# A change to a kernel

A Trainium2 kernel in raw Bass for eight cores. Each change is traced through the code before it is run; then its result is given, and at the end why.

## The inputs

From the reference program:

~~~python
kernel_name = 'mk_dlrm_tower_d1_rec_r8_fe93c4'
~~~

The reference program's inputs, by name, type and shape, before any split over the cores:

~~~text
dense_ctx: float32 [2048, 16]
ids: int32 [2048, 27]
tbl_0: float32 [1000, 128]
tbl_1: float32 [1250, 128]
tbl_2: float32 [1000, 128]
tbl_3: float32 [1000, 128]
tbl_4: float32 [12500, 128]
tbl_5: float32 [1250, 128]
tbl_6: float32 [1000, 128]
tbl_7: float32 [1000, 128]
tbl_8: float32 [12500, 128]
tbl_9: float32 [125000, 128]
tbl_10: float32 [12500, 128]
tbl_11: float32 [1000, 128]
tbl_12: float32 [1000, 128]
tbl_13: float32 [12500, 128]
tbl_14: float32 [12500, 128]
tbl_15: float32 [12500, 128]
tbl_16: float32 [1250, 128]
tbl_17: float32 [12500, 128]
tbl_18: float32 [1000, 128]
tbl_19: float32 [12500, 128]
tbl_20: float32 [1000, 128]
tbl_21: float32 [1000, 128]
tbl_22: float32 [1000, 128]
tbl_23: float32 [1000, 128]
tbl_24: float32 [12500, 128]
tbl_25: float32 [1000, 128]
tbl_26: float32 [1000, 128]
W_top1: float32 [367, 512]
b_top1: float32 [512]
W_top2: float32 [512, 256]
b_top2: float32 [256]
W_top3: float32 [256, 1]
~~~

## The kernel

This version passes the check below.

~~~python
from contextlib import ExitStack
import numpy as np
import concourse.bass as bass
from concourse import mybir
F32 = mybir.dt.float32
F32R = mybir.dt.float32r
I32 = mybir.dt.int32
ALU = mybir.AluOpType
ACT = mybir.ActivationFunctionType
P = 128
CORES = 8
BATCH = 2048
B = BATCH // CORES
HALVES = B // P
F = 27
D = 128
CTX = 16
H1, H2 = 512, 256
PAIRS = F * (F - 1) // 2
ROWS = 1000
CHUNKS = -(-ROWS // P)
ONE_HOT = (0, 2, 3, 6, 11, 12, 20, 21, 22, 23, 25, 26)
UNIT = 2
HOT_UNITS = len(ONE_HOT) // UNIT
RAW_SLOTS = 4
SPLIT_SLOTS = 4
HOT_SLOTS = 3
ACT_CHUNKS = (0, 2, 2, 1, 2, 2)
GATHERED = tuple(f for f in range(F) if f not in ONE_HOT)
SIZES = (4, 4, 4, 3)
assert sum(SIZES) == len(GATHERED)
ROW_ORDER = [(h, k) for h in range(HALVES) for k in range(len(SIZES))]
ROW_UNITS = [GATHERED[sum(SIZES[:k]):sum(SIZES[:k + 1])] for k in range(len(SIZES))]
COLUMNS = ONE_HOT + GATHERED
FS = 32
J = 4
DUPS = FS - F
COPIES = ((0, 32, 10, 0, 4), (1, 32, 14, 0, 4), (2, 32, 18, 0, 4), (3, F, 22, 0, 4))
OVER = ((2, 21, 5, 3, 1), (3, 21, 6, 0, 4), (0, 10, 21, 0, 4), (1, DUPS, 1, 0, 4), (2, 10, 25, 0, 2))
CTX_Q = 3
CTX_ROWS = slice(32 * CTX_Q + F, 32 * CTX_Q + FS)
CTX_J = J
CTX_PAD = DUPS * CTX_J - CTX
STRIP = P // 4
GROUPS = 8
BANKS = 8
X_BANKS = (0, 1)
GRAM_BANKS = (range(4, 8), range(0, 4))
L1_BANKS = (4, 5, 4, 5)
L2_BANKS = ((6, 7), (0, 1))
Y_BANK = 2
assert GROUPS * len(GRAM_BANKS[0]) == STRIP
ACT_SAMPLES = (0, 1)
DVE_SAMPLES = (2, 3)
T1 = H1 // P
T2 = H2 // P
W3_AT = T1 * H2
B1_AT = W3_AT + T2
B2_AT = B1_AT + T1
REST = B2_AT + T2
WHOLE_UNITS = 1
WHOLE = WHOLE_UNITS * UNIT
assert WHOLE <= RAW_SLOTS
FILLS = (("hot", 0), ("hot", 1), ("row", 0, 0), ("hot", 2), ("row", 0, 1), ("row", 0, 2), ("hot", 3),
         ("row", 0, 3), ("hot", 4), ("row", 1, 0), ("hot", 5), ("row", 1, 1), ("row", 1, 2), ("row", 1, 3))
def fills_of(h):
    return 1 + max(i for i, s in enumerate(FILLS) if s[0] == "hot" or s[1] <= h)
def build(nc, ids, hot_ids, ctx_t, tables, hot_tables, w1z, rest, out):
    ctx = ExitStack()
    with ctx:
        def sb(name, shape, dt=F32):
            return ctx.enter_context(nc.sbuf_tensor(name, shape, dt))
        def psum(name, shape):
            return ctx.enter_context(nc.psum_tensor(name, shape, F32))
        def sem(name):
            return ctx.enter_context(nc.semaphore(name))
        ident = sb("ident", [P, P])
        row_of = sb("row_of", [P, CHUNKS])
        minus_row = sb("minus_row", [P, CHUNKS])
        ids_sb = sb("ids_sb", [P, HALVES, F], I32)
        hot_ids_sb = sb("hot_ids_sb", [P, HOT_UNITS, UNIT * B], I32)
        raw = sb("raw", [P, RAW_SLOTS, CHUNKS * D])
        tab_hi = sb("tab_hi", [P, SPLIT_SLOTS, CHUNKS * D], F32R)
        tab_lo = sb("tab_lo", [P, SPLIT_SLOTS, CHUNKS * D], F32R)
        one_hot = sb("one_hot", [P, HOT_SLOTS, CHUNKS, UNIT * B], F32R)
        rows = sb("rows", [P, HALVES, len(GATHERED), D])
        x = sb("x", [P, B, FS])
        z = sb("z", [P, J, B])
        w1 = sb("w1", [P, J, H1])
        rest_sb = sb("rest_sb", [P, REST])
        h1 = sb("h1", [P, T1, B])
        h2 = sb("h2", [P, T2, B])
        y = sb("y", [1, B])
        banks = psum("banks", [P, BANKS, 512])
        y_ps = banks[0:1, Y_BANK, 0:B]
        def w2(k, c):
            return rest_sb[:, k * H2 + c * P:k * H2 + (c + 1) * P]
        def w3(c):
            return rest_sb[:, W3_AT + c:W3_AT + c + 1]
        def b1(t):
            return rest_sb[:, B1_AT + t:B1_AT + t + 1]
        def b2(c):
            return rest_sb[:, B2_AT + c:B2_AT + c + 1]
        ids_loaded = sem("ids_loaded")
        hot_ids_loaded = [sem(f"hot_ids_loaded{u}") for u in range(HOT_UNITS)]
        raw_loaded = [sem(f"raw_loaded{i}") for i in range(RAW_SLOTS)]
        w1_loaded = sem("w1_loaded")
        rest_loaded = sem("rest_loaded")
        ctx_loaded = sem("ctx_loaded")
        gathered = [[sem(f"gathered{h}_{k}") for k in range(len(SIZES))] for h in range(HALVES)]
        stored = sem("stored")
        ident_zero = sem("ident_zero")
        ident_done = sem("ident_done")
        row_done = sem("row_done")
        x_dups_done = sem("x_dups_done")
        oh_ready = sem("oh_ready")
        oh_act_ready = sem("oh_act_ready")
        distance_done = sem("distance_done")
        minus_row_done = sem("minus_row_done")
        hot_done = sem("hot_done")
        tab_hi_done = sem("tab_hi_done")
        tab_lo_done = sem("tab_lo_done")
        transposed = sem("transposed")
        x_out = sem("x_out")
        gram_ready = sem("gram_ready")
        z_under_act = sem("z_under_act")
        z_under_dve = sem("z_under_dve")
        z_act = sem("z_act")
        z_dve = sem("z_dve")
        l1_ready = sem("l1_ready")
        relu1_act = sem("relu1_act")
        relu1_dve = sem("relu1_dve")
        l2_ready = sem("l2_ready")
        relu2_act = sem("relu2_act")
        relu2_dve = sem("relu2_dve")
        y_ready = sem("y_ready")
        y_done = sem("y_done")
        def half(h):
            return slice(h * P, (h + 1) * P)
        def copy_pairs(engine, copy, h, samples, under, signal):
            src = banks[:, GRAM_BANKS[h][0]:GRAM_BANKS[h][-1] + 1, 0:GROUPS * 2 * F].rearrange(
                "p a (g e m) -> p e m a g", e=2, m=F)
            dst = z[:, :, half(h)].rearrange("p j (s a g) -> p s j a g", s=4, g=GROUPS)
            def place(s, rect):
                q, rows, column, j, n = rect
                return copy(dst[32 * q:32 * q + rows, s, j:j + n],
                            src[32 * s:32 * s + rows, s % 2, column:column + n])
            engine.wait_ge(gram_ready, h + 1)
            for s in samples:
                for rect in COPIES:
                    last = place(s, rect)
                last.then_inc(under, 1)
            for n, s in enumerate(samples):
                engine.wait_ge(under, len(samples) * h + n + 1)
                for rect in OVER:
                    last = place(s, rect)
            last.then_inc(signal, 1)
        block = ctx.enter_context(nc.Block())
        @block.sync
        def _(sp):
            def load_hot_ids(u):
                sp.dma_start(hot_ids_sb[:, u, :],
                             hot_ids[u:u + 1, :].to_broadcast([P, UNIT * B])).then_inc(hot_ids_loaded[u], 16)
            def load_table(i):
                before = i - RAW_SLOTS
                if 0 <= before < WHOLE:
                    sp.wait_ge(hot_done, before + 1)
                elif before >= 0:
                    sp.wait_ge(tab_lo_done, before - WHOLE + 1)
                sp.dma_start(raw[:, i % RAW_SLOTS, :], hot_tables[i, :, :]).then_inc(raw_loaded[i % RAW_SLOTS], 16)
            sp.dma_start(ids_sb[:, :, :], ids.rearrange("(h p) f -> p h f", p=P)).then_inc(ids_loaded, 16)
            load_hot_ids(0)
            for i in range(RAW_SLOTS):
                load_table(i)
                load_hot_ids(i + 1)
            load_hot_ids(5)
            sp.dma_start(z[CTX_ROWS, 0:CTX_J, :], ctx_t.rearrange("(r j) b -> r j b", j=CTX_J)).then_inc(ctx_loaded, 16)
            for i in range(RAW_SLOTS, len(ONE_HOT)):
                load_table(i)
            sp.dma_start(w1[:, :, :], w1z).then_inc(w1_loaded, 16)
            sp.dma_start(rest_sb[:, :], rest).then_inc(rest_loaded, 16)
            sp.wait_ge(y_done, 1)
            sp.dma_start(out.rearrange("b o -> o b"), y[:, :]).then_inc(stored, 16)
            sp.wait_ge(stored, 16)
        @block.gpsimd
        def _(pool):
            pool.memset(ident[:, :], 0.0).then_inc(ident_zero, 1)
            pool.wait_ge(ident_zero, 1)
            pool.affine_select(out=ident[:, :], in_=ident[:, :], compare_op=ALU.not_equal, fill=1.0,
                               base=0, pattern=[[-1, P]], channel_multiplier=1).then_inc(ident_done, 1)
            pool.iota(row_of[:, :], pattern=[[1, CHUNKS]], base=0, channel_multiplier=CHUNKS,
                      allow_small_or_imprecise_dtypes=True).then_inc(row_done, 1)
            pool.wait_ge(ids_loaded, 16)
            for h, k in ROW_ORDER:
                for f in ROW_UNITS[k]:
                    pool.indirect_dma_start(
                        out=rows[:, h, GATHERED.index(f), :], out_offset=None, in_=tables[f][:, :],
                        in_offset=bass.IndirectOffsetOnAxis(ap=ids_sb[:, h, f:f + 1], axis=0),
                    ).then_inc(gathered[h][k], 16)
        @block.vector
        def _(dve):
            def compare(u, chunks):
                dve.wait_ge(hot_ids_loaded[u], 16)
                if u >= HOT_SLOTS:
                    dve.wait_ge(hot_done, UNIT * (u - HOT_SLOTS + 1))
                for c in chunks:
                    dve.tensor_scalar(one_hot[:, u % HOT_SLOTS, c, :], hot_ids_sb[:, u, :],
                                      row_of[:, c:c + 1], None, ALU.is_equal).then_inc(oh_ready, 1)
            def split_table(i):
                dve.wait_ge(tab_hi_done, i - WHOLE + 1)
                slot = (i - WHOLE) % SPLIT_SLOTS
                dve.tensor_tensor(tab_lo[:, slot, :], raw[:, i % RAW_SLOTS, :], tab_hi[:, slot, :].bitcast(F32),
                                  ALU.subtract).then_inc(tab_lo_done, 1)
            def copy_dups():
                dve.wait_ge(x_out, FILLS.index(("hot", (DUPS - 1) // UNIT)) + 1)
                dve.tensor_copy(x[:, :, F:FS], x[:, :, 0:DUPS]).then_inc(x_dups_done, 1)
            def copy_z(h):
                copy_pairs(dve, dve.tensor_copy, h, DVE_SAMPLES, z_under_dve, z_dve)
            def relu1(h, t):
                if (h, t) == (0, 1):
                    dve.wait_ge(rest_loaded, 16)
                dve.wait_ge(l1_ready, T1 * h + t + 1)
                dve.tensor_scalar(h1[:, t, half(h)], banks[:, L1_BANKS[t], 0:P], b1(t), 0.0,
                                  ALU.add, ALU.max).then_inc(relu1_dve, 1)
            def relu2(h):
                dve.wait_ge(l2_ready, h + 1)
                dve.tensor_scalar(h2[:, 1, half(h)], banks[:, L2_BANKS[h][1], 0:P], b2(1), 0.0,
                                  ALU.add, ALU.max).then_inc(relu2_dve, 1)
            dve.wait_ge(row_done, 1)
            compare(0, range(8))
            compare(1, range(6))
            compare(2, range(6))
            split_table(2)
            split_table(3)
            compare(3, range(5))
            split_table(4)
            compare(3, range(5, 7))
            split_table(5)
            split_table(6)
            split_table(7)
            compare(4, range(6))
            split_table(8)
            split_table(9)
            compare(5, range(6))
            split_table(10)
            split_table(11)
            copy_dups()
            copy_z(0)
            copy_z(1)
            relu1(0, 1)
            relu1(0, 3)
            relu2(0)
            relu1(1, 1)
            relu1(1, 3)
            relu2(1)
            dve.wait_ge(y_ready, HALVES)
            dve.tensor_copy(y[:, :].rearrange("o (h i s) -> o h s i", h=HALVES, s=4),
                            y_ps.rearrange("o (h s i) -> o h s i", h=HALVES, s=4)).then_inc(y_done, 1)
        @block.scalar
        def _(act):
            act.wait_ge(row_done, 1)
            act.activation(minus_row[:, :], row_of[:, :], ACT.Copy, scale=-1.0).then_inc(minus_row_done, 1)
            def compare(u):
                act.wait_ge(minus_row_done, 1)
                act.wait_ge(hot_ids_loaded[u], 16)
                if u >= HOT_SLOTS:
                    act.wait_ge(hot_done, UNIT * (u - HOT_SLOTS + 1))
                chunks = range(CHUNKS - ACT_CHUNKS[u], CHUNKS)
                for c in chunks:
                    act.activation(one_hot[:, u % HOT_SLOTS, c, :], hot_ids_sb[:, u, :], ACT.Abs,
                                   bias=minus_row[:, c:c + 1]).then_inc(distance_done, 1)
                for n, c in enumerate(chunks):
                    act.wait_ge(distance_done, sum(ACT_CHUNKS[:u]) + n + 1)
                    at = one_hot[:, u % HOT_SLOTS, c, :]
                    act.activation(at, at.bitcast(F32), ACT.Relu, bias=1.0, scale=-1.0).then_inc(oh_act_ready, 1)
            def split_table(i):
                act.wait_ge(raw_loaded[i % RAW_SLOTS], 16 * (i // RAW_SLOTS + 1))
                if i - WHOLE >= SPLIT_SLOTS:
                    act.wait_ge(hot_done, i - SPLIT_SLOTS + 1)
                act.copy(tab_hi[:, (i - WHOLE) % SPLIT_SLOTS, :], raw[:, i % RAW_SLOTS, :]).then_inc(tab_hi_done, 1)
            def copy_x(unit, s0, ns, at):
                c = COLUMNS.index(unit[0])
                act.copy(x[:, s0:s0 + ns, c:c + len(unit)],
                         banks[:, X_BANKS[at % len(X_BANKS)], 0:len(unit) * ns].rearrange("p (f b) -> p b f", b=ns)
                         ).then_inc(x_out, 1)
            def copy_hot(u):
                act.wait_ge(hot_done, UNIT * (u + 1))
                copy_x(ONE_HOT[UNIT * u:UNIT * u + UNIT], 0, B, FILLS.index(("hot", u)))
            def copy_rows(h, k):
                act.wait_ge(transposed, ROW_ORDER.index((h, k)) + 1)
                copy_x(ROW_UNITS[k], h * P, P, FILLS.index(("row", h, k)))
            def copy_z(h):
                copy_pairs(act, act.copy, h, ACT_SAMPLES, z_under_act, z_act)
            def relu1(h, t):
                if (h, t) == (0, 0):
                    act.wait_ge(rest_loaded, 16)
                act.wait_ge(l1_ready, T1 * h + t + 1)
                act.activation(h1[:, t, half(h)], banks[:, L1_BANKS[t], 0:P], ACT.Relu,
                               bias=b1(t)).then_inc(relu1_act, 1)
            def relu2(h):
                act.wait_ge(l2_ready, h + 1)
                act.activation(h2[:, 0, half(h)], banks[:, L2_BANKS[h][0], 0:P], ACT.Relu,
                               bias=b2(0)).then_inc(relu2_act, 1)
            compare(1)
            compare(2)
            split_table(2)
            split_table(3)
            copy_hot(0)
            compare(3)
            split_table(4)
            split_table(5)
            copy_hot(1)
            split_table(6)
            copy_rows(0, 0)
            split_table(7)
            copy_hot(2)
            copy_rows(0, 1)
            split_table(8)
            copy_rows(0, 2)
            split_table(9)
            compare(4)
            copy_hot(3)
            copy_rows(0, 3)
            split_table(10)
            split_table(11)
            compare(5)
            copy_hot(4)
            copy_rows(1, 0)
            copy_hot(5)
            copy_rows(1, 1)
            copy_rows(1, 2)
            copy_rows(1, 3)
            copy_z(0)
            copy_z(1)
            relu1(0, 0)
            relu1(0, 2)
            relu2(0)
            relu1(1, 0)
            relu1(1, 2)
            relu2(1)
        @block.tensor
        def _(pe):
            def bank_free(fill):
                at = FILLS.index(fill)
                if at >= len(X_BANKS):
                    pe.wait_ge(x_out, at - len(X_BANKS) + 1)
                return banks[:, X_BANKS[at % len(X_BANKS)], :]
            def hot_unit(u):
                dst = bank_free(("hot", u))
                whole = u < WHOLE_UNITS
                for i in range(UNIT):
                    table = UNIT * u + i
                    slot = (table - WHOLE) % SPLIT_SLOTS
                    if whole:
                        pe.wait_ge(raw_loaded[table], 16)
                        parts = [raw[:, table, :]]
                    else:
                        pe.wait_ge(tab_lo_done, table - WHOLE + 1)
                        parts = [tab_hi[:, slot, :], tab_lo[:, slot, :]]
                    for c in range(CHUNKS):
                        if i == 0:
                            own = CHUNKS - ACT_CHUNKS[u]
                            if c < own:
                                pe.wait_ge(oh_ready, CHUNKS * u - sum(ACT_CHUNKS[:u]) + c + 1)
                            else:
                                pe.wait_ge(oh_act_ready, sum(ACT_CHUNKS[:u]) + c - own + 1)
                        hot = one_hot[:, u % HOT_SLOTS, c, i * B:(i + 1) * B]
                        if whole:
                            hot = hot.bitcast(F32)
                        for n, part in enumerate(parts):
                            last = pe.matmul(dst[:, i * B:(i + 1) * B], part[:, c * D:(c + 1) * D], hot,
                                             start=(c == n == 0), stop=(c == CHUNKS - 1 and n == len(parts) - 1))
                    last.then_inc(hot_done, 1)
            def row_unit(h, k):
                dst = bank_free(("row", h, k))
                if (h, k) == (0, 0):
                    pe.wait_ge(ident_done, 1)
                pe.wait_ge(gathered[h][k], 16 * len(ROW_UNITS[k]))
                for i, f in enumerate(ROW_UNITS[k]):
                    last = pe.transpose(dst[:, i * P:(i + 1) * P], rows[:, h, GATHERED.index(f), :], ident[:, :])
                last.then_inc(transposed, 1)
            def gram(h):
                pe.wait_ge(x_out, fills_of(h))
                if h == 0:
                    pe.wait_ge(x_dups_done, 1)
                for i in range(STRIP):
                    bank, at = GRAM_BANKS[h][i // GROUPS], i % GROUPS * 2 * F
                    for s in (0, 2):
                        s0 = h * P + 4 * i + s
                        last = pe.matmul(banks[32 * s:32 * s + 2 * FS, bank, at:at + 2 * F],
                                         x[:, s0:s0 + 2, :].rearrange("p b f -> p (b f)"), x[:, s0:s0 + 2, 0:F],
                                         start=True, stop=True)
                last.then_inc(gram_ready, 1)
            def wait_relu1(h, t):
                pe.wait_ge(relu1_dve if t % 2 else relu1_act, T1 // 2 * h + t // 2 + 1)
            def layer1(h, t):
                if (h, t) == (0, 0):
                    pe.wait_ge(w1_loaded, 16)
                    pe.wait_ge(ctx_loaded, 16)
                if t == 0:
                    pe.wait_ge(z_act, h + 1)
                    pe.wait_ge(z_dve, h + 1)
                if L1_BANKS[t] in L1_BANKS[:t]:
                    wait_relu1(h, t - 2)
                dst = banks[:, L1_BANKS[t], 0:P]
                for j in range(J):
                    last = pe.matmul(dst, w1[:, j, t * P:(t + 1) * P], z[:, j, half(h)],
                                     start=(j == 0), stop=(j == J - 1))
                last.then_inc(l1_ready, 1)
            def layer2(h, t):
                if (h, t) == (0, 0):
                    pe.wait_ge(rest_loaded, 16)
                wait_relu1(h, t)
                for c in range(T2):
                    last = pe.matmul(banks[:, L2_BANKS[h][c], 0:P], w2(t, c), h1[:, t, half(h)],
                                     start=(t == 0), stop=(t == T1 - 1))
                if t == T1 - 1:
                    last.then_inc(l2_ready, 1)
            def layer3(h):
                for c, done in enumerate((relu2_act, relu2_dve)):
                    pe.wait_ge(done, h + 1)
                    last = pe.matmul(y_ps[:, half(h)], w3(c), h2[:, c, half(h)], start=(c == 0), stop=(c == T2 - 1))
                last.then_inc(y_ready, 1)
            hot_unit(0)
            hot_unit(1)
            row_unit(0, 0)
            hot_unit(2)
            row_unit(0, 1)
            row_unit(0, 2)
            hot_unit(3)
            row_unit(0, 3)
            hot_unit(4)
            row_unit(1, 0)
            hot_unit(5)
            row_unit(1, 1)
            row_unit(1, 2)
            row_unit(1, 3)
            gram(0)
            gram(1)
            layer1(0, 0)
            layer1(0, 1)
            layer2(0, 0)
            layer1(0, 2)
            layer2(0, 1)
            layer1(0, 3)
            layer2(0, 2)
            layer2(0, 3)
            layer1(1, 0)
            layer1(1, 1)
            layer3(0)
            layer2(1, 0)
            layer1(1, 2)
            layer2(1, 1)
            layer1(1, 3)
            layer2(1, 2)
            layer2(1, 3)
            layer3(1)
def w1_rows():
    column = np.full((4, FS, J), -1)
    for q, rows, first, j, n in COPIES + OVER:
        column[q, :rows, j:j + n] = range(first, first + n)
    unused = PAIRS + CTX
    at = np.full((4, FS, J), unused)
    met = set()
    for cell in np.ndindex(*column.shape):
        a, b = sorted((COLUMNS[cell[1] % F], COLUMNS[column[cell]]))
        if column[cell] >= 0 and a != b and (a, b) not in met:
            met.add((a, b))
            at[cell] = a * F - a * (a + 1) // 2 + b - a - 1
    at[CTX_Q, F:FS, 0:CTX_J] = (PAIRS + np.arange(CTX + CTX_PAD).clip(max=CTX)).reshape(-1, CTX_J)
    assert sorted(at[at != unused]) == [*range(unused)]
    return at.reshape(P, J)
def by_strip(a):
    return a.reshape(len(a), -1, STRIP, 4).swapaxes(2, 3).reshape(len(a), -1)
def by_partition(a):
    return a.reshape(-1, P, a.shape[-1]).transpose(1, 0, 2).reshape(P, -1)
def kernel(**inputs):
    import concourse.bacc as bacc
    from concourse.bass_utils import run_bass_kernel_spmd as run
    nc = bacc.Bacc("TRN2", target_bir_lowering=False, num_devices=CORES)
    arrays = [{} for _ in range(CORES)]
    def given(name, of_core):
        for core in range(CORES):
            arrays[core]["in_" + name] = of_core[core]
        a = of_core[0]
        return nc.dram_tensor("in_" + name, a.shape, mybir.dt.from_np(a.dtype), kind="ExternalInput").ap()
    def repeated(name, a):
        return given(name, [np.ascontiguousarray(a)] * CORES)
    def split(name, a, axis, shape):
        return given(name, [np.ascontiguousarray(part).reshape(shape) for part in np.split(a, CORES, axis)])
    ids = np.asarray(inputs["ids"])
    w1 = np.asarray(inputs["W_top1"])
    padded = np.concatenate([w1, np.zeros((1, H1), w1.dtype)])
    rest = np.concatenate([by_partition(np.asarray(a).reshape(-1, n)) for a, n in (
        (inputs["W_top2"], H2), (inputs["W_top3"], 1), (inputs["b_top1"], 1), (inputs["b_top2"], 1))], 1)
    hot = [np.asarray(inputs[f"tbl_{f}"]) for f in ONE_HOT]
    pad = np.zeros((P * CHUNKS - ROWS, D), hot[0].dtype)
    hot_tables = np.stack([np.concatenate([t, pad]).reshape(P, CHUNKS * D) for t in hot])
    args = [split("ids", ids, 0, (B, F)),
            split("hot_ids", ids.T[list(ONE_HOT)], 1, (HOT_UNITS, UNIT * B)),
            split("ctx_t", by_strip(np.pad(np.asarray(inputs["dense_ctx"]).T, ((0, CTX_PAD), (0, 0)))), 1,
                  (CTX + CTX_PAD, B)),
            {f: repeated(f"tbl_{f}", inputs[f"tbl_{f}"]) for f in GATHERED},
            repeated("hot_tables", hot_tables), repeated("w1z", padded[w1_rows()]), repeated("rest", rest)]
    out = nc.dram_tensor("out_0", (B, 1), F32, kind="ExternalOutput").ap()
    build(nc, *args, out)
    r = run(nc, arrays, core_ids=list(range(CORES)))
    return np.concatenate([r.results[core]["out_0"] for core in range(CORES)])
~~~

## The check

Each version is built for the chip and then run in the instruction-level simulator with its race detector on. The run must end, and the outputs must be finite and agree with the reference within bounds. A version can fail by a data race, a semaphore race, a deadlock, NaN or inf, wrong values, a read of memory that it has not written, or a refusal by the build. The simulator fills memory that was never written with NaN and refuses most reads of bytes that still belong to an earlier tile.

## Change 1, to the kernel above

~~~diff
--- before.py
+++ after.py
@@ -46,9 +46,9 @@
 BANKS = 8
 X_BANKS = (0, 1)
 GRAM_BANKS = (range(4, 8), range(0, 4))
-L1_BANKS = (4, 5, 4, 5)
-L2_BANKS = ((6, 7), (0, 1))
-Y_BANK = 2
+L1_BANKS = GRAM_BANKS
+L2_BANKS = ((4, 5), (6, 7))
+Y_BANK = 0
 assert GROUPS * len(GRAM_BANKS[0]) == STRIP
 ACT_SAMPLES = (0, 1)
 DVE_SAMPLES = (2, 3)
@@ -179,7 +179,7 @@
                 load_table(i)
             sp.dma_start(w1[:, :, :], w1z).then_inc(w1_loaded, 16)
             sp.dma_start(rest_sb[:, :], rest).then_inc(rest_loaded, 16)
-            sp.wait_ge(y_done, 1)
+            sp.wait_ge(y_done, HALVES)
             sp.dma_start(out.rearrange("b o -> o b"), y[:, :]).then_inc(stored, 16)
             sp.wait_ge(stored, 16)
         @block.gpsimd
@@ -220,8 +220,12 @@
                 if (h, t) == (0, 1):
                     dve.wait_ge(rest_loaded, 16)
                 dve.wait_ge(l1_ready, T1 * h + t + 1)
-                dve.tensor_scalar(h1[:, t, half(h)], banks[:, L1_BANKS[t], 0:P], b1(t), 0.0,
+                dve.tensor_scalar(h1[:, t, half(h)], banks[:, L1_BANKS[h][t], 0:P], b1(t), 0.0,
                                   ALU.add, ALU.max).then_inc(relu1_dve, 1)
+            def copy_y(h):
+                dve.wait_ge(y_ready, h + 1)
+                dve.tensor_copy(y[:, half(h)].rearrange("o (i s) -> o i s", s=4),
+                                y_ps[:, half(h)].rearrange("o (s i) -> o i s", s=4)).then_inc(y_done, 1)
             def relu2(h):
                 dve.wait_ge(l2_ready, h + 1)
                 dve.tensor_scalar(h2[:, 1, half(h)], banks[:, L2_BANKS[h][1], 0:P], b2(1), 0.0,
@@ -249,13 +253,12 @@
             copy_z(1)
             relu1(0, 1)
             relu1(0, 3)
-            relu2(0)
             relu1(1, 1)
             relu1(1, 3)
+            relu2(0)
             relu2(1)
-            dve.wait_ge(y_ready, HALVES)
-            dve.tensor_copy(y[:, :].rearrange("o (h i s) -> o h s i", h=HALVES, s=4),
-                            y_ps.rearrange("o (h s i) -> o h s i", h=HALVES, s=4)).then_inc(y_done, 1)
+            copy_y(0)
+            copy_y(1)
         @block.scalar
         def _(act):
             act.wait_ge(row_done, 1)
@@ -295,7 +298,7 @@
                 if (h, t) == (0, 0):
                     act.wait_ge(rest_loaded, 16)
                 act.wait_ge(l1_ready, T1 * h + t + 1)
-                act.activation(h1[:, t, half(h)], banks[:, L1_BANKS[t], 0:P], ACT.Relu,
+                act.activation(h1[:, t, half(h)], banks[:, L1_BANKS[h][t], 0:P], ACT.Relu,
                                bias=b1(t)).then_inc(relu1_act, 1)
             def relu2(h):
                 act.wait_ge(l2_ready, h + 1)
@@ -334,9 +337,9 @@
             copy_z(1)
             relu1(0, 0)
             relu1(0, 2)
-            relu2(0)
             relu1(1, 0)
             relu1(1, 2)
+            relu2(0)
             relu2(1)
         @block.tensor
         def _(pe):
@@ -400,9 +403,7 @@
                 if t == 0:
                     pe.wait_ge(z_act, h + 1)
                     pe.wait_ge(z_dve, h + 1)
-                if L1_BANKS[t] in L1_BANKS[:t]:
-                    wait_relu1(h, t - 2)
-                dst = banks[:, L1_BANKS[t], 0:P]
+                dst = banks[:, L1_BANKS[h][t], 0:P]
                 for j in range(J):
                     last = pe.matmul(dst, w1[:, j, t * P:(t + 1) * P], z[:, j, half(h)],
                                      start=(j == 0), stop=(j == J - 1))
@@ -411,6 +412,8 @@
                 if (h, t) == (0, 0):
                     pe.wait_ge(rest_loaded, 16)
                 wait_relu1(h, t)
+                if (h, t) == (0, 0):
+                    wait_relu1(0, 1)
                 for c in range(T2):
                     last = pe.matmul(banks[:, L2_BANKS[h][c], 0:P], w2(t, c), h1[:, t, half(h)],
                                      start=(t == 0), stop=(t == T1 - 1))
@@ -439,21 +442,21 @@
             gram(1)
             layer1(0, 0)
             layer1(0, 1)
+            layer1(0, 2)
+            layer1(0, 3)
+            layer1(1, 0)
+            layer1(1, 1)
+            layer1(1, 2)
+            layer1(1, 3)
             layer2(0, 0)
-            layer1(0, 2)
             layer2(0, 1)
-            layer1(0, 3)
             layer2(0, 2)
             layer2(0, 3)
-            layer1(1, 0)
-            layer1(1, 1)
-            layer3(0)
             layer2(1, 0)
-            layer1(1, 2)
             layer2(1, 1)
-            layer1(1, 3)
             layer2(1, 2)
             layer2(1, 3)
+            layer3(0)
             layer3(1)
 def w1_rows():
     column = np.full((4, FS, J), -1)
~~~

### Trace

1. Hunks in order.
   - Constants: `L1_BANKS = GRAM_BANKS`, so half 0 uses banks 4, 5, 6, 7 and half 1 uses 0, 1, 2, 3. `L2_BANKS` becomes (4,5) and (6,7). `Y_BANK` becomes 0, so `y_ps` is partition 0, bank 0, columns 0:256.
   - SP: the output DMA waits `y_done` 2 instead of 1.
   - DVE: `relu1` indexes `L1_BANKS[h][t]`. New `copy_y(h)` waits `y_ready` h+1, copies 128 columns and increments `y_done`. The order becomes relu1 ×4, relu2(0), relu2(1), copy_y(0), copy_y(1).
   - ACT: same bank index; relu2(0) moves after relu1(1,2).
   - PE: layer1 loses its wait on relu1 for bank reuse; layer2(0,0) gains `wait_relu1(0, 1)`; all eight layer1 calls come first, then eight layer2, then layer3(0), layer3(1).

2. Can layer1 overwrite gram data still being read? layer1(0,0) passes `pe.wait_ge(z_act, h + 1)` and the `z_dve` wait at 1, the last increments of copy_z(0) on each engine; those copies are the readers of banks 4..7. layer1(1,0) waits for 2 on both, covering the readers of banks 0..3. While layer1(0,t) writes banks 4..7, copy_z(1) reads banks 0..3, which is another set. layer1(0) reads z half 0 while z half 1 is written, so the bytes differ.

3. The removed wait `wait_relu1(h, t - 2)` guarded banks 4 and 5 against being used twice within one half. The eight layer1 outputs now have eight distinct banks: 4, 5, 6, 7, 0, 1, 2, 3. No bank is written twice before layer2, so nothing remains for that wait to guard. relu1(0,0) on bank 4 may run beside PE on bank 5 or later, which is a different bank.

4. Semaphore counts for layer1. PE increments `l1_ready` in order (0,0)..(1,3), values 1..8. ACT waits 1, 3, 5, 7; DVE waits 2, 4, 6, 8. Those match T1*h+t+1. ACT increments `relu1_act` for (0,0), (0,2), (1,0), (1,2) as 1..4; `wait_relu1(h,t)` asks 2h + t//2 + 1, so (1,0) asks 3 and (1,3) asks `relu1_dve` 4. These match.

5. Are layer2 banks free? layer2(0,0) writes banks 4 (c=0) and 5 (c=1). Bank 4's reader relu1(0,0) is covered by `relu1_act` 1; bank 5's reader relu1(0,1) by the added wait on `relu1_dve` 1. Without that line bank 5 would have been exposed. layer2(1,0) writes 6 and 7; their readers relu1(0,2) and relu1(0,3) are covered by the waits in layer2(0,2) and layer2(0,3), earlier on the same PE queue. The two accumulation groups of each layer2 half sit in different banks, so `start=(t == 0)` on one does not clear the other's bits.

6. Does relu2 collide with PE? relu2(0) reads banks 4 and 5 after `l2_ready` 1. From then PE writes banks 6 and 7, then bank 0. relu2(1) reads 6 and 7 after `l2_ready` 2, while PE goes to bank 0. ACT takes 4 or 6 and DVE 5 or 7, never the same bank.

7. Is bank 0 free at layer3(0)? Its last reader is relu1(1,0) on ACT, and layer2(1,0) waited for `relu1_act` 3, its increment. The gram(1) data in bank 0 was consumed before layer1(1,0). Free.

8. Deadlock question: PE's layer1 needs only z copies, weights and `ctx_loaded`; relu1 needs only `l1_ready` and, for half 0's first tile on each engine, `rest_loaded`; layer2 needs relu1; relu2 needs layer2; layer3 needs relu2; copy_y needs layer3. On DVE, relu2(1) stands ahead of copy_y(0), and relu2(1) needs only `l2_ready` 2, which PE gives before layer3(0). No cycle. SP's wait of 2 equals the two copy_y increments.

9. Values in copy_y: destination `"o (i s) -> o i s"` and source `"o (s i) -> o i s"` with s=4 both have shape [1, 32, 4]. The old copy mapped `y[h i s]` from `y_ps[h s i]`; the new one does the same within each half. Reading fp32 PSUM on VectorE is legal.

10. What orders copy_y(0) against layer3(1)? Both touch bank 0, partition 0: copy_y(0) reads columns 0:128, layer3(1) writes columns 128:256. copy_y(0) waits `dve.wait_ge(y_ready, h + 1)`, that is 1, which layer3(0) supplies. layer3(1) waits `relu2_act` 2 and `relu2_dve` 2. It has no wait on `y_done`, and copy_y(0) does not wait for `y_ready` 2. The former single copy waited for `HALVES`, so PE had finished with the bank before DVE read it; that wait is gone.

11. Can the two truly overlap? On DVE, relu2(1) increments `relu2_dve` to 2, and copy_y(0) is next with `y_ready` 1, normally already met because layer3(0) needed only relu2(0). The same increment releases PE's c=1 matmul of layer3(1) into bank 0. One event therefore starts both the PE write and the DVE read. The c=0 matmul can also overlap, being tied only to `relu2_act` 2.

12. Do disjoint columns excuse it? The Trainium skill's PSUM page says that two engines on one bank and 32-partition quadrant at once collide, disjoint columns included; readers mostly get wrong data and an error is raised. Partition 0 puts both in quadrant 0. The `start=True` of layer3(1) clears bits only, so half 0's sums survive as bytes; the fault is the unordered access itself. copy_y(1) waits for `y_ready` 2 and is safe.

13. Weighing: layers 1 and 2 are ordered bank by bank, and the counts agree. The one exposed pair is copy_y(0) on DVE against layer3(1) on PE in bank 0, unordered on every schedule and likely concurrent. The bytes are disjoint, so a detector comparing bytes alone would let it by with correct values; the check, however, names bank conflicts among its data races. The forecast is a data race as a PSUM bank conflict.

Verdict before the run: it fails with a data race (chance of passing: 20 in 100).

### Result

The version failed with a data race.

~~~text
PsumBankConflict: PSUM bank conflict (core 0): DVE READ(banks) and the earlier PE WRITE(banks) both use PSUM bank 0, partitions 0-31, and nothing orders them: the earlier instruction is PE instruction #386 and engine DVE is only synchronized with PE instructions through #384.
Prior Instruction I-962 :  PE Matmult wait:S[relu2_dve]>=2 out=[dt.float32@banks_set+128:[[4096, 1], [1, 128]]] in=[dt.float32@h2_set+384:[[512, 128], [1, 128]], dt.float32@rest_sb_set+1025:[[1032, 128], [1, 1]]] start_tensor_calc=False stop_tensor_calc=True tile_size=(128, 32) tile_position=(0, 0)  update:S[y_ready]++1
Current Instruction I-315 : DVE TensorCopy wait:S[y_ready]>=1 out=[dt.float32@y_set:[[256, 1], [1, 128]]] in=[dt.float32@banks_set:[[4096, 1], [1, 32], [32, 4]]]  update:S[y_done]++1
~~~

## Trying a fix

Step 10 found this fault. DVE I-315 is copy_y(0), waiting y_ready>=1; PE instruction #386, I-962, is layer3(1)'s c=1 matmul, waiting relu2_dve>=2, at bank 0 column 128. DVE is synchronized only through #384. Separate banks for the halves remove the conflict and retain per-half copying.

~~~diff
--- before.py
+++ after.py
@@ -49,5 +49,5 @@
 L1_BANKS = GRAM_BANKS
 L2_BANKS = ((4, 5), (6, 7))
-Y_BANK = 0
+Y_BANKS = (0, 1)
 assert GROUPS * len(GRAM_BANKS[0]) == STRIP
 ACT_SAMPLES = (0, 1)
@@ -93,5 +93,6 @@
         y = sb("y", [1, B])
         banks = psum("banks", [P, BANKS, 512])
-        y_ps = banks[0:1, Y_BANK, 0:B]
+        def y_ps(h):
+            return banks[0:1, Y_BANKS[h], 0:P]
         def w2(k, c):
             return rest_sb[:, k * H2 + c * P:k * H2 + (c + 1) * P]
@@ -226,5 +227,5 @@
                 dve.wait_ge(y_ready, h + 1)
                 dve.tensor_copy(y[:, half(h)].rearrange("o (i s) -> o i s", s=4),
-                                y_ps[:, half(h)].rearrange("o (s i) -> o i s", s=4)).then_inc(y_done, 1)
+                                y_ps(h).rearrange("o (s i) -> o i s", s=4)).then_inc(y_done, 1)
             def relu2(h):
                 dve.wait_ge(l2_ready, h + 1)
@@ -423,5 +424,5 @@
                 for c, done in enumerate((relu2_act, relu2_dve)):
                     pe.wait_ge(done, h + 1)
-                    last = pe.matmul(y_ps[:, half(h)], w3(c), h2[:, c, half(h)], start=(c == 0), stop=(c == T2 - 1))
+                    last = pe.matmul(y_ps(h), w3(c), h2[:, c, half(h)], start=(c == 0), stop=(c == T2 - 1))
                 last.then_inc(y_ready, 1)
             hot_unit(0)
~~~

layer3(1) now writes bank 1 while copy_y(0) reads bank 0. Bank 1's last reader, relu1(1, 1), is covered by layer2(1, 1)'s wait for relu1_dve 3, earlier on PE. copy_y(1) still waits for y_ready 2. Counts and output columns stay unchanged. The remaining risk is a different conflict hidden by the first; the bank order recounted elsewhere shows none. Chance of passing: 95 in 100.

The patched version passed the check.

The run confirms that separate banks leave no conflict for the check to report; the patched version was not run on a chip. The patch cures the fault and keeps the split copy and its possible overlap with layer3(1), at the cost of a second bank for the outputs. A wait for `y_done` 1 before layer3(1)'s first matmul would also order the pair, but would give up that overlap.

## Why change 1 failed

The rule that decides is in the message and on the Trainium skill's PSUM page: two engines on one bank and 32-partition quadrant must be ordered, even where their bytes are disjoint. Before the change, `dve.wait_ge(y_ready, HALVES)` stood before the single copy and protected it.

A chip would be exposed too: the page reports `PSUM_COLLISION` and mostly wrong reads when such accesses overlap. Not run on a chip here.

The trace in hindsight. Steps 10 to 12 decided it and hold: step 10 found the missing order, step 11 the likely overlap, step 12 the bank rule. Step 13, however, says that the check names bank conflicts among its data races; the printed check names only data races, and it is the message that shows a bank conflict counted as one.

The result settles step 13's doubt about a detector that compares bytes alone: this one tracks banks and partitions. The patched version's pass fits steps 2 to 7, since it leaves the bank orders of layers 1 and 2 unchanged. It also puts layer3(1) in bank 1, whose last reader, relu1(1,1), is awaited in layer2(1,1).

To carry over. When one PSUM evacuation that waited for all groups is split so that each part waits only for its own group, check whether a later group's matmul still writes the same bank and quadrant with nothing to order it against that part, disjoint columns notwithstanding.
